# A change to a kernel

A Trainium2 kernel in raw Bass. Each change is traced through the code before it is run; then its result is given, and at the end why.

## The inputs

From the reference program:

~~~python
kernel_name = 'mk_gnn_preln_d2_gnn_r16_a24de4'
~~~

The reference program's inputs, by name, type and shape:

~~~text
x: float32 [6250, 256]
src: int32 [100000]
dst: int32 [100000]
L0_gnn_W0_self: float32 [256, 256]
L0_gnn_W0_neigh: float32 [256, 256]
L0_gnn_b0: float32 [256]
L0_gnn_W1_self: float32 [256, 256]
L0_gnn_W1_neigh: float32 [256, 256]
L0_gnn_b1: float32 [256]
L0_gnn_W2_self: float32 [256, 256]
L0_gnn_W2_neigh: float32 [256, 256]
L0_gnn_b2: float32 [256]
L1_gnn_Wq: float32 [256, 256]
L1_gnn_bq: float32 [256]
L1_gnn_Wk: float32 [256, 256]
L1_gnn_bk: float32 [256]
L1_gnn_Wv: float32 [256, 256]
L1_gnn_bv: float32 [256]
L1_gnn_Wo: float32 [256, 256]
L1_gnn_bo: float32 [256]
L1_gnn_W1: float32 [256, 512]
L1_gnn_b1: float32 [512]
L1_gnn_W2: float32 [512, 256]
L1_gnn_b2: float32 [256]
L1_gnn_bn1_g: float32 [256]
L1_gnn_bn1_b: float32 [256]
L1_gnn_bn2_g: float32 [256]
L1_gnn_bn2_b: float32 [256]
~~~

## The kernel

This version passes the check below. Parts that the changes do not touch are left out, as marked.

~~~python
from contextlib import ExitStack
import concourse.bass as bass
from concourse import mybir
P = 128
ALU = mybir.AluOpType
ACT = mybir.ActivationFunctionType
AX = mybir.AxisListType
F32 = mybir.dt.float32
BF16 = mybir.dt.bfloat16
I32 = mybir.dt.int32
BIG = 1.0e30
EPS = 1e-5
SLOPE = 0.2
HEADS = 8
BJ = 4
BE = P * BJ
SLOTS = 7
AHEAD = 4
CHUNKS = 14
def gnn_kernel(nc, x, src, dst, sage_w, sage_b, Wq, bq, Wk, bk, Wv, bv, Wo, bo, W1, b1, W2, b2,
               bn1_g, bn1_b, bn2_g, bn2_b, out):
    N, D = x.shape
    E = src.shape[0]
    DF = W1.shape[1]
    C = D // HEADS
    KD, KF = D // P, DF // P
    NT = -(-N // P)
    NP = NT * P
    NL = N - (NT - 1) * P
    NB = -(-E // BE)
    EP = NB * BE
    VS = D + HEADS
    AUX = 2 * HEADS + 1
    CB = NB // CHUNKS
    CE = CB * BE
    CP = CHUNKS * HEADS
    COLS = NB * BJ
    BT = 4
    BN = BT * P
    BATCHES = NT // BT
    GO = 7
    ROUNDS = NB // SLOTS
    assert NB % SLOTS == 0 and NB % CHUNKS == 0 and KD == 2 and CP <= P
    assert NT % GO == 0 and BATCHES % 2 == 0 and NT - BATCHES * BT == 1
    def dram(name, shape, dt=F32):
        return nc.dram_tensor(name, shape, dt, kind="Internal").ap()
# ... lines 47 to 49 left out
    hln_dram = dram("hln_dram", (NT, P, D))
    vs_table = dram("vs_table", (NP, VS))
# ... lines 52 to 54 left out
    with ExitStack() as ctx:
        def sb(name, shape, dt=F32):
            return ctx.enter_context(nc.sbuf_tensor(name, shape, dt))
        def ps(name, shape):
            return ctx.enter_context(nc.psum_tensor(name, shape, F32))
        def sem(name):
            return ctx.enter_context(nc.semaphore(name))
        hN_words, ring_words = NT * D, SLOTS * BJ * VS
        T = CE + 2
        arena_words = 4 * T + T // 2 + 2 * COLS * HEADS
        arena = sb("arena", [P, arena_words])
        o_late = 2 * T
# ... lines 67 to 82 left out
        o_se = 4 * T + T // 2
        s_src = arena[:, o_se:o_se + COLS * HEADS].rearrange("p (k h) -> p k h", h=HEADS)
        s_dst = arena[:, o_se + COLS * HEADS:o_se + 2 * COLS * HEADS].rearrange("p (k h) -> p k h", h=HEADS)
        aux_e = arena[:, 0:COLS * AUX].rearrange("p (k a) -> p k a", a=AUX)
        assert COLS * AUX <= 2 * T and x_rows_o + 7 * D <= o_se and ring_words <= 2 * COLS * HEADS
        h_cols = arena[:, o_late:o_late + hN_words].rearrange("p (t f n) -> p t f n", f=KD, n=P)
        v_ring = arena[:, o_se:o_se + SLOTS * BJ * (D + AUX)].rearrange("p (s w) -> p s w", w=D + AUX)
        o_f1 = o_late + hN_words
        f1 = arena[:, o_f1:o_f1 + 2 * KF * BN].rearrange("p (i m n) -> p i m n", i=2, m=KF)
        assert o_f1 + 2 * KF * BN <= o_se
        o_late_w = o_se + SLOTS * BJ * (D + AUX)
        w_o = arena[:, o_late_w:o_late_w + KD * D].rearrange("p (k d) -> p k d", k=KD)
        w_1 = arena[:, o_late_w + KD * D:o_late_w + KD * (D + DF)].rearrange("p (k d) -> p k d", k=KD)
        w_2 = arena[:, o_late_w + KD * (D + DF):o_late_w + KD * (D + DF) + KF * D].rearrange("p (k d) -> p k d", k=KF)
        assert o_late_w + KD * (D + DF) + KF * D <= arena_words
        b_sage = sb("b_sage", [1, 3, D])
        b_qkv = arena[:, x_rows_o:x_rows_o + 3 * D]
        cols = sb("cols", [P, 5 * KD + KF + KD])
        ident = sb("ident", [P, P])
# ... lines 102 to 105 left out
        iota_t = sb("iota_t", [P, P])
# ... lines 107 to 120 left out
        mean, h_self, x_tile = (tiles3[:, i * D:(i + 1) * D] for i in range(3))
# ... lines 122 to 124 left out
        small = sb("small", [P, 64])
# ... lines 126 to 132 left out
        agg, dense, dense2, aux_ps = (banks[:, i, :] for i in (0, 2, 3, 4))
# ... lines 134 to 139 left out
        def col(name, k):
            return cols[:, col_of[name][0] + k:col_of[name][0] + k + 1]
# ... lines 142 to 149 left out
        WALK = 9
        block = ctx.enter_context(nc.Block())
        def wait(eng, semaphore, value):
            if not isinstance(value, int) or value > 0:
                eng.wait_ge(semaphore, value)
        def first_and_rest(eng, n, body):
            body(0)
            with eng.Fori(1, n) as t:
                body(t)
        def pipeline(eng, n, depth, step):
            for t in range(depth):
                step(t)
            with eng.Fori(depth, n) as t:
                step(t)
            for t in range(n, n + depth):
                step(t)
        def there(t):
            return not isinstance(t, int) or 0 <= t < NT
        def apart(eng):
            eng.sem_inc(passed, 1)
# ... lines 170 to 180 left out
        CONSTS = 16 * len(setup_dmas)
# ... lines 182 to 196 left out
        def setup_scalar(act):
            for to, of in setup_dmas:
                act.dma_start(to, of).then_inc(const_in, 16)
# ... lines 200 to 214 left out
        NCONST = 11
        def setup_vector(dve):
# ... lines 217 to 220 left out
            def link(ins):
                step[0] += 1
                ins.then_inc(walk_made, 1)
                dve.wait_ge(walk_made, step[0])
# ... lines 225 to 233 left out
            NI = NB + SLOTS
# ... lines 235 to 245 left out
        WALKED = WALK + 1
# ... lines 247 to 256 left out
        G = 7
        def norm_x_sync(sp):
            sp.wait_ge(walk_made, WALKED)
            xt = x[0:(NT - 1) * P, :].rearrange("(t p) d -> p t d", p=P)
            for g in range(0, NT - 1, 12):
                sp.dma_start(h_nodes[:, g:g + 12, :], xt[:, g:g + 12, :]).then_inc(ln_loaded, 16)
            sp.wait_ge(pad_zero, 1)
            sp.dma_start(h_nodes[0:NL, NT - 1, :], x[(NT - 1) * P:N, :]).then_inc(ln_loaded, 16)
            sp.wait_ge(ln_loaded, 16 * ((NT - 1) // 12 + 1))
            sp.dma_start(x_pad.rearrange("t p d -> p t d"), h_nodes[:, :, :]).then_inc(x_padded, 16)
        def rstd_and_shift(dve, var_sem, sqrt_sem, fold_sem):
            dve.tensor_scalar(rstd[:], bn2[:, :, 1], EPS, None, ALU.add).then_inc(var_sem, 1)
            dve.wait_ge(sqrt_sem, 1)
            dve.reciprocal(rstd[:], rstd[:]).then_inc(fold_sem, 1)
            dve.wait_ge(fold_sem, 1)
            dve.scalar_tensor_tensor(shift[:], bn2[:, :, 0], -1.0, rstd[:], ALU.mult, ALU.mult).then_inc(fold_sem, 1)
        def norm_x_vector(dve):
            dve.wait_ge(walk_made, WALKED)
            dve.memset(h_nodes[:, NT - 1, :], 0.0).then_inc(pad_zero, 1)
            dve.wait_ge(ln_loaded, 16 * ((NT - 1) // 12 + 1))
            with dve.Fori(0, NT) as t:
                dve.bn_stats(bn6[:, 0, t, :], h_nodes[:, t, :]).then_inc(ln_stats, 1)
            dve.wait_ge(ln_stats, NT)
            for t in range(NT):
                dve.bn_aggr(bn2[:, t, :], bn6[:, 0, t, :]).then_inc(ln_aggr, 1)
            dve.wait_ge(ln_aggr, NT)
            rstd_and_shift(dve, ln_var, ln_sqrt, ln_fold)
        def norm_x_scalar(act):
            act.wait_ge(ln_var, 1)
            act.activation(rstd[:], rstd[:], ACT.Sqrt).then_inc(ln_sqrt, 1)
            act.wait_ge(ln_fold, 2)
            act.wait_ge(x_padded, 16)
            with act.Fori(0, NT) as t:
                act.activation(h_nodes[:, t, :], h_nodes[:, t, :], ACT.Relu,
                               bias=shift[:, bass.ds(t, 1)], scale=rstd[:, bass.ds(t, 1)]).then_inc(ln_done, 1)
                act.wait_ge(ln_done, t + 1)
                act.dma_start(tables[0].rearrange("(t p) d -> t p d", p=P)[t], h_nodes[:, t, :]).then_inc(stored0, 16)
        PAIRS = NB + NT - 1
        TOTAL = dict(staged=ROUNDS + 1, slots_free=AHEAD + NB, rows_ready=NB, onehot_used=BJ * PAIRS,
                     onehot_made=BJ * PAIRS, base_moved=NT, agg_done=NT, deg=2 * NT, mean_made=NT, self_made=NT,
                     turned=NT, lhs_made=NT, out_done=NT, h_made=NT, stored=16 * NT, landed=16 * BJ * ROUNDS)
        W = {n: sem(n) for n in TOTAL if n != "landed"}
# ... lines 299 to 301 left out
        def since(name, w, v):
            return v + w * TOTAL[name]
        def gathers(pool, w, table, width, may_fill):
            IR = SLOTS * BJ
            def stage_indices(first, half):
                pool.tensor_copy(idx[:, half, :], src_e[:, bass.ds(first, IR)]).then_inc(W["staged"], 1)
# ... lines 308 to 310 left out
            def rounds(i2):
                for half in range(2):
                    i = i2 * 2 + half
                    pool.wait_ge(W["staged"], since("staged", w, i + 1))
                    for s in range(SLOTS):
                        may_fill(i, s)
                        apart(pool)
                        for j in range(BJ):
                            k = s * BJ + j
                            pool.indirect_dma_start(ring[:, k, 0:width], None, table,
                                                    bass.IndirectOffsetOnAxis(idx[:, half, k:k + 1], 0)).then_inc(landed[s], 16)
                    stage_indices((i + 1) * IR, 1 - half)
            first_and_rest(pool, ROUNDS // 2, rounds)
        def pairs_of(eng, i):
            return eng.value_load(need[0:1, bass.ds(i, 1)], min_val=0, max_val=BJ * (NB + NT + 1))
        def relay(sp, w):
            sp.sem_inc(W["slots_free"], AHEAD)
            with sp.Fori(0, ROUNDS) as i:
                for s in range(SLOTS):
                    sp.wait_ge(W["onehot_used"], since("onehot_used", w, pairs_of(sp, i * SLOTS + s + AHEAD)))
                    sp.sem_inc(W["slots_free"], 1)
                    sp.wait_ge(landed[s], since("landed", w, (i + 1) * (16 * BJ)))
                    sp.sem_inc(W["rows_ready"], 1)
        def span(eng, t):
            b0 = eng.value_load(tile_block[0:1, bass.ds(t, 1)], min_val=0, max_val=NB - 1)
            b1 = eng.value_load(tile_block[0:1, bass.ds(t + 1, 1)], min_val=0, max_val=NB - 1)
            return b0, b1
        def onehots(dve, w, t):
            dve.tensor_scalar(iota_t[:], iota_n[:], tile_base[:, bass.ds(t, 1)], None, ALU.add).then_inc(W["base_moved"], 1)
            dve.wait_ge(W["base_moved"], since("base_moved", min(w, 3), t + 1))
            b0, b1 = span(dve, t)
            with dve.Fori(b0, b1 + 1) as b:
                for j in range(BJ):
                    dve.wait_ge(W["onehot_used"], since("onehot_used", w, (b + t) * BJ + j + 1))
                    dve.tensor_scalar(onehot[:, j, :], iota_t[:], dst_e[:, bass.ds(b * BJ + j, 1)], None,
                                      ALU.is_equal).then_inc(W["onehot_made"], 1)
        def sage_gpsimd(pool, l):
            pool.wait_ge(*((stored0, 16 * NT) if l == 0 else (W["stored"], l * TOTAL["stored"])))
            pool.wait_ge(consts_made, NCONST)
            def may_fill(i, s):
                pool.wait_ge(W["slots_free"], since("slots_free", l, i * SLOTS + s + 1))
            gathers(pool, l, tables[l], D, may_fill)
        def sage_sync(sp, l):
            relay(sp, l)
        def sage_tensor(pe, l):
# ... lines 356 to 361 left out
            def tile(t):
                b0, b1 = span(pe, t)
                wait(pe, W["mean_made"], since("mean_made", l, t))
                pe.matmul(agg[:, 0:D + 1], zero_l[:], zero_r[:, 0:D + 1], start=True, stop=False)
                with pe.Fori(b0, b1 + 1) as b:
                    pe.wait_ge(W["rows_ready"], since("rows_ready", l, b + 1))
                    for j in range(BJ):
                        pe.wait_ge(W["onehot_made"], since("onehot_made", l, (b + t) * BJ + j + 1))
                        pe.matmul(agg[:, 0:D + 1], onehot[:, j, :], ring[:, (b % SLOTS) * BJ + j, 0:D + 1],
                                  start=False, stop=False).then_inc(W["onehot_used"], 1)
                pe.matmul(agg[:, 0:D + 1], zero_l[:], zero_r[:, 0:D + 1], start=False, stop=True).then_inc(W["agg_done"], 1)
                wait(pe, W["lhs_made"], since("lhs_made", l, t))
                pe.wait_ge(W["self_made"], since("self_made", l, t + 1))
                for k in range(KD):
                    pe.transpose(tp[:, KD + k, :], h_self[:, k * P:(k + 1) * P], ident[:])
                pe.wait_ge(W["mean_made"], since("mean_made", l, t + 1))
                for k in range(KD):
                    last = pe.transpose(tp[:, k, :], mean[:, k * P:(k + 1) * P], ident[:])
                last.then_inc(W["turned"], 1)
                wait(pe, W["h_made"], since("h_made", l, t))
                pe.matmul(dense[:, 0:D], ones_row[:], b_sage[0:1, l, :], start=True, stop=False)
                pe.wait_ge(W["lhs_made"], since("lhs_made", l, t + 1))
                for k in range(2 * KD):
                    last = pe.matmul(dense[:, 0:D], lhs[:, k, :], w_sage[:, l, k, :], start=False, stop=k == 2 * KD - 1)
                last.then_inc(W["out_done"], 1)
            first_and_rest(pe, NT, tile)
        def sage_vector(dve, l):
            def tile(t):
                onehots(dve, l, t)
                dve.wait_ge(W["agg_done"], since("agg_done", l, t + 1))
                dve.tensor_scalar(small[:, 0:1], agg[:, D:D + 1], 1.0, None, ALU.max).then_inc(W["deg"], 1)
                dve.wait_ge(W["deg"], since("deg", l, 2 * t + 1))
                dve.reciprocal(small[:, 1:2], small[:, 0:1]).then_inc(W["deg"], 1)
                dve.wait_ge(W["deg"], since("deg", l, 2 * t + 2))
                wait(dve, W["turned"], since("turned", l, t))
                dve.tensor_scalar(mean[:], agg[:, 0:D], small[:, 1:2], None, ALU.mult).then_inc(W["mean_made"], 1)
                if l == 2:
                    dve.wait_ge(x_in, 16 * t + 16)
                    dve.wait_ge(W["out_done"], since("out_done", l, t + 1))
                    dve.tensor_tensor(h_nodes[:, t, :], dense[:, 0:D], x_tile[:], ALU.add).then_inc(W["h_made"], 1)
                    dve.wait_ge(W["h_made"], since("h_made", l, t + 1))
                    dve.bn_stats(bn6[:, 0, t, :], h_nodes[:, t, :]).then_inc(x1_stats, 1)
            first_and_rest(dve, NT, tile)
        def sage_scalar(act, l):
            def tile(t):
                wait(act, W["turned"], since("turned", l, t))
                act.activation(h_self[:], h_nodes[:, t, :], ACT.Copy).then_inc(W["self_made"], 1)
                if l == 2:
                    wait(act, W["h_made"], since("h_made", l, t))
                    act.dma_start(x_tile[:], x_pad[t]).then_inc(x_in, 16)
                act.wait_ge(W["turned"], since("turned", l, t + 1))
                wait(act, W["out_done"], since("out_done", l, t))
                act.activation(lhs[:], tp[:], ACT.Copy).then_inc(W["lhs_made"], 1)
                act.wait_ge(W["out_done"], since("out_done", l, t + 1))
                if l < 2:
                    apart(act)
                    act.activation(h_nodes[:, t, :], dense[:, 0:D], ACT.Relu).then_inc(W["h_made"], 1)
                act.wait_ge(W["h_made"], since("h_made", l, t + 1))
                to = tables[l + 1].rearrange("(t p) d -> t p d", p=P)[t] if l < 2 else x1_dram[t]
                act.dma_start(to, h_nodes[:, t, :]).then_inc(W["stored"], 16)
            first_and_rest(act, NT, tile)
        Q = {n: sem(f"q_{n}") for n in ("aggr", "var", "sqrt", "fold", "h_made", "turned", "lhs_made", "out_done",
                                        "taken", "step", "s_made", "hln_out", "vs_out")}
        def project_vector(dve):
# ... lines 426 to 430 left out
            def tile(t):
                dve.wait_ge(Q["out_done"], t + 1)
                dve.tensor_tensor(qk[:], dense[:], b_qkv[:, 0:2 * D], ALU.add).then_inc(Q["step"], 1)
                wait(dve, Q["vs_out"], 16 * t)
                dve.tensor_tensor(vs_tile[:, 0:D], dense2[:, 0:D], b_qkv[:, 2 * D:3 * D], ALU.add).then_inc(Q["taken"], 1)
                dve.wait_ge(Q["step"], t * 4 + 1)
                dve.tensor_tensor(qk[:, 0:D], qk[:, 0:D], qk[:, D:2 * D], ALU.mult).then_inc(Q["step"], 1)
                dve.wait_ge(Q["step"], t * 4 + 2)
                dve.tensor_reduce(small[:, 8:8 + HEADS], qk[:, 0:D].rearrange("p (h c) -> p h c", h=HEADS), AX.X,
                                  ALU.add).then_inc(Q["step"], 1)
                dve.wait_ge(Q["step"], t * 4 + 3)
                dve.tensor_scalar(s_node[:, t, :], small[:, 8:8 + HEADS], float(C) ** -0.5, None, ALU.mult).then_inc(Q["step"], 1)
                dve.wait_ge(Q["step"], t * 4 + 4)
                apart(dve)
                dve.tensor_copy(vs_tile[:, D:VS], s_node[:, t, :]).then_inc(Q["s_made"], 1)
            first_and_rest(dve, NT, tile)
        def project_scalar(act):
# ... lines 448 to 450 left out
            def tile(t):
                wait(act, Q["turned"], t)
                wait(act, Q["hln_out"], 16 * t)
                act.activation(h_self[:], h_nodes[:, t, :], ACT.Relu, bias=shift[:, bass.ds(t, 1)],
                               scale=rstd[:, bass.ds(t, 1)]).then_inc(Q["h_made"], 1)
                act.wait_ge(Q["h_made"], t + 1)
                act.dma_start(hln_dram[t], h_self[:]).then_inc(Q["hln_out"], 16)
                act.wait_ge(Q["turned"], t + 1)
                wait(act, Q["out_done"], t)
                act.activation(lhs[:, 0:KD, :], tp[:, 0:KD, :], ACT.Copy).then_inc(Q["lhs_made"], 1)
            first_and_rest(act, NT, tile)
            act.wait_ge(Q["hln_out"], 16 * NT)
        def project_sync(sp):
            with sp.Fori(0, NT) as t:
                sp.wait_ge(Q["s_made"], t + 1)
                sp.dma_start(vs_table.rearrange("(t p) d -> t p d", p=P)[t], vs_tile[:]).then_inc(Q["vs_out"], 16)
        def project_tensor(pe):
            def tile(t):
                pe.wait_ge(Q["h_made"], t + 1)
                wait(pe, Q["lhs_made"], t)
                for k in range(KD):
                    last = pe.transpose(tp[:, k, :], h_self[:, k * P:(k + 1) * P], ident[:])
                last.then_inc(Q["turned"], 1)
                pe.wait_ge(Q["lhs_made"], t + 1)
                wait(pe, Q["taken"], t)
                for k in range(KD):
                    pe.matmul(dense[:], lhs[:, k, :], w_qkv[:, k, 0:2 * D], start=k == 0, stop=k == KD - 1)
                for k in range(KD):
                    last = pe.matmul(dense2[:, 0:D], lhs[:, k, :], w_qkv[:, k, 2 * D:3 * D], start=k == 0, stop=k == KD - 1)
                last.then_inc(Q["out_done"], 1)
            first_and_rest(pe, NT, tile)
        A = {n: sem(f"a_{n}") for n in ("s_taken", "zeroed", "sd_added",
# ... lines 483 to 485 left out
        VS_DONE = 16 * NT
        def gather_values_gpsimd(pool):
            pool.wait_ge(Q["vs_out"], VS_DONE)
            def may_fill(i, s):
                wait(pool, a_stored[s], i * 16)
                pool.wait_ge(A["s_taken"], i * SLOTS + s + 1)
            gathers(pool, 3, vs_table, VS, may_fill)
        def gather_values_sync(sp):
            def one_round(i):
                for s in range(SLOTS):
                    b = i * SLOTS + s
                    sp.wait_ge(W["onehot_used"], since("onehot_used", 3, pairs_of(sp, b)))
                    sp.dma_start(dst_b[:, s, :], dst_ext[0:1, bass.ds(b * BE + 1, BE)].broadcast_to([P, BE])).then_inc(sp_in[s], 16)
                    if s > 0 or not isinstance(i, int):
                        sp.wait_ge(sp_in[s - 1], (i + 1) * 16 if s > 0 else i * 16)
                        sp.sem_inc(A["dst_ready"], 1)
                    sp.wait_ge(landed[s], since("landed", 3, (i + 1) * (16 * BJ)))
                    sp.dma_start(v_edges[b].rearrange("p (j d) -> p j d", d=D),
                                 ring[:, s * BJ:(s + 1) * BJ, 0:D]).then_inc(a_stored[s], 16)
# ... lines 505 to 507 left out
        def gather_values_scalar(act):
            act.sem_inc(A["s_taken"], SLOTS)
            with act.Fori(0, ROUNDS) as i:
                for s in range(SLOTS):
                    act.wait_ge(landed[s], since("landed", 3, (i + 1) * (16 * BJ)))
                    act.activation(s_src[:, bass.ds((i * SLOTS + s) * BJ, BJ), :], ring[:, s * BJ:(s + 1) * BJ, D:VS],
                                   ACT.Copy).then_inc(A["s_taken"], 1)
# ... lines 515 to 532 left out
        def gather_values_tensor(pe):
            pe.wait_ge(Q["step"], 4 * NT)
            with pe.Fori(0, NT) as t:
                b0, b1 = span(pe, t)
                with pe.Fori(b0, b1 + 1) as b:
                    pe.wait_ge(A["sd_added"], b + t + 1)
                    for j in range(BJ):
                        pe.wait_ge(W["onehot_made"], since("onehot_made", 3, (b + t) * BJ + j + 1))
                        pe.matmul(aux_ps[:, j * HEADS:(j + 1) * HEADS], onehot[:, j, :], s_node[:, t, :],
                                  start=True, stop=True, skip_group_check=True).then_inc(W["onehot_used"], 1)
        B = {n: sem(f"b_{n}") for n in ("loaded", "step", "turned", "taken", "alpha", "keep", "scan", "row", "rowps",
                                        "colps", "max_made", "back", "back_taken", "args", "exps", "aux_made")}
        BG = CB
        def softmax_sync(sp):
            sp.wait_ge(A["s_taken"], SLOTS + NB)
            for s in range(SLOTS):
                sp.wait_ge(a_stored[s], 16 * ROUNDS)
            for c in range(CHUNKS):
                sp.dma_start(dst_t[c * HEADS:(c + 1) * HEADS, 0:T],
                             dst_ext[0:1, c * CE:c * CE + T].broadcast_to([HEADS, T])).then_inc(B["loaded"], 16)
            sp.dma_start(dst_i[:].rearrange("p (b j) -> p b j", j=BJ),
                         dst_ext[0:1, 0:EP].rearrange("a (b p j) -> (a p) b j", p=P, j=BJ)).then_inc(B["loaded"], 16)
# ... lines 555 to 576 left out
        def softmax_scalar(act):
            for g in range(BG):
                act.wait_ge(B["turned"], g + 1)
                act.activation(alpha_t[:, g * BE:(g + 1) * BE].rearrange("q (p j) -> q p j", j=BJ),
                               tp[0:CP, :, :].rearrange("q j p -> q p j"), ACT.Copy).then_inc(B["taken"], 1)
            for g in range(BG):
                act.wait_ge(B["back"], g + 1)
                to = max_e.rearrange("p (c k) h -> p k c h", c=CHUNKS)[:, g * BJ:(g + 1) * BJ]
                act.activation(to, dense[:, 0:BJ * CP].rearrange("p (j c h) -> p j c h", j=BJ, h=HEADS), ACT.Copy).then_inc(B["back_taken"], 1)
            act.wait_ge(B["args"], 1)
            act.activation(aux_e[:, :, 0:HEADS], s_src[:], ACT.Exp).then_inc(B["exps"], 1)
            act.wait_ge(B["args"], 2)
            act.activation(aux_e[:, :, HEADS:2 * HEADS], s_dst[:], ACT.Exp).then_inc(B["exps"], 1)
        def softmax_vector(dve):
            steps = [0]
            def link(ins):
                steps[0] += 1
                ins.then_inc(B["step"], 1)
                dve.wait_ge(B["step"], steps[0])
# ... lines 596 to 612 left out
            for d in range(2):
# ... lines 614 to 621 left out
                link(dve.tensor_copy(ccol[0:CP, 2:3], in_edge))
                dve.tensor_tensor(ccol[0:CP, 1:2], in_edge, same, ALU.add).then_inc(B["scan"], 1)
                dve.wait_ge(B["rowps"], d + 1)
                link(dve.tensor_copy(crow[0:1, 0:3, :].rearrange("a k (h c) -> a k h c", h=HEADS),
# ... lines 626 to 639 left out
            dve.wait_ge(B["back_taken"], BG)
            link(dve.tensor_tensor(max_e[:], max_e[:], s_dst[:], ALU.max))
            dve.tensor_tensor(s_src[:], s_src[:], max_e[:], ALU.subtract).then_inc(B["args"], 1)
            dve.tensor_tensor(s_dst[:], s_dst[:], max_e[:], ALU.subtract).then_inc(B["args"], 1)
            link(dve.tensor_tensor(aux_e[:, :, 2 * HEADS], dst_i[:], dst_e[:], ALU.is_lt))
            dve.wait_ge(B["exps"], 2)
            own = aux_e[:, :, HEADS:2 * HEADS]
            dve.tensor_tensor(own, own, aux_e[:, :, 2 * HEADS:AUX].broadcast_to([P, COLS, HEADS]),
                              ALU.mult).then_inc(B["aux_made"], 1)
        C2 = {n: sem(f"c_{n}") for n in ("aux_there", "rows_ready", "agg_done", "step", "attn_made", "v_in", "hln_in",
                                         "turned", "lhs_made", "out_done", "h_made", "stats")}
        late_in = sem("late_in")
        def weigh_sync(sp):
            sp.wait_ge(B["exps"], 2)
            for to, of in ((w_o, Wo), (w_1, W1), (w_2, W2)):
                sp.dma_start(to, of.rearrange("(k p) n -> p k n", p=P)).then_inc(late_in, 16)
            with sp.Fori(0, ROUNDS) as i:
                for s in range(SLOTS):
                    b = i * SLOTS + s
                    sp.wait_ge(W["onehot_used"], since("onehot_used", 4, pairs_of(sp, b)))
                    sp.dma_start(v_ring[:, s * BJ:(s + 1) * BJ, 0:D],
                                 v_edges[b].rearrange("p (j d) -> p j d", d=D)).then_inc(sp_in[s], 16)
        def weigh_gpsimd(pool):
            pool.wait_ge(B["aux_made"], 1)
            with pool.Fori(0, ROUNDS) as i:
                for s in range(SLOTS):
                    pool.wait_ge(sp_in[s], (i + 1) * 16 + 16 * ROUNDS)
                    apart(pool)
                    of_b = bass.ds((i * SLOTS + s) * BJ, BJ)
                    pool.tensor_copy(v_ring[:, s * BJ:(s + 1) * BJ, D:D + AUX], aux_e[:, of_b, :]).then_inc(C2["aux_there"], 1)
                    v = v_ring[:, s * BJ:(s + 1) * BJ, 0:D].rearrange("p j (h c) -> p j h c", h=HEADS)
                    w = aux_e[:, of_b, 0:HEADS].rearrange("p j (h o) -> p j h o", o=1)
                    pool.tensor_tensor(v, v, w.broadcast_to([P, BJ, HEADS, C]), ALU.mult).then_inc(C2["rows_ready"], 1)
        def weigh_tensor(pe):
            pe.wait_ge(late_in, 48)
            AW = D + AUX
            def step(t):
                if there(t):
                    b0, b1 = span(pe, t)
                    wait(pe, C2["attn_made"], t)
                    pe.matmul(agg[:, 0:AW], zero_l[:], zero_r[:, 0:AW], start=True, stop=False)
                    with pe.Fori(b0, b1 + 1) as b:
                        pe.wait_ge(C2["aux_there"], b + 1)
                        apart(pe)
                        pe.wait_ge(C2["rows_ready"], b + 1)
                        for j in range(BJ):
                            pe.wait_ge(W["onehot_made"], since("onehot_made", 4, (b + t) * BJ + j + 1))
                            pe.matmul(agg[:, 0:AW], onehot[:, j, :], v_ring[:, (b % SLOTS) * BJ + j, :],
                                      start=False, stop=False).then_inc(W["onehot_used"], 1)
                    pe.matmul(agg[:, 0:AW], zero_l[:], zero_r[:, 0:AW], start=False, stop=True).then_inc(C2["agg_done"], 1)
                if there(t - 1):
                    pe.wait_ge(C2["attn_made"], t)
                    wait(pe, C2["lhs_made"], t - 1)
                    for k in range(KD):
                        last = pe.transpose(tp[:, k, :], mean[:, k * P:(k + 1) * P], ident[:])
                    last.then_inc(C2["turned"], 1)
                if there(t - 2):
                    pe.wait_ge(C2["lhs_made"], t - 1)
                    wait(pe, C2["h_made"], KD * (t - 2))
                    pe.wait_ge(C2["hln_in"], 16 * (t - 1))
                    for f in range(KD):
                        fs = slice(f * P, (f + 1) * P)
                        for k in range(KD):
                            pe.matmul(dense[:, fs], w_o[:, k, fs], lhs[:, k, :], start=k == 0, stop=False)
                        last = pe.matmul(dense[:, fs], h_self[:, fs], ident[:], start=False, stop=True)
                    last.then_inc(C2["out_done"], 1)
            pipeline(pe, NT, 2, step)
        def weigh_vector(dve):
            missing, own, den = small[:, 0:1], small[:, 8:16], small[:, 16:24]
            def heads(a):
                return a.rearrange("p (h c) -> p h c", h=HEADS)
            def spread(a):
                return a.rearrange("p (h o) -> p h o", o=1).broadcast_to([P, HEADS, C])
            def tile_step(t):
                if there(t):
                    onehots(dve, 4, t)
                    dve.wait_ge(C2["agg_done"], t + 1)
                    k = 6
                    step = C2["step"]
                    dve.tensor_scalar(missing, agg[:, D + 2 * HEADS:D + AUX], -1.0, 1.0, ALU.mult, ALU.add).then_inc(step, 1)
                    dve.wait_ge(step, t * k + 1)
                    dve.tensor_scalar(own, agg[:, D + HEADS:D + 2 * HEADS], missing, None, ALU.add).then_inc(step, 1)
                    dve.wait_ge(step, t * k + 2)
                    dve.tensor_tensor(den, agg[:, D:D + HEADS], own, ALU.add).then_inc(step, 1)
                    dve.wait_ge(step, t * k + 3)
                    dve.reciprocal(den, den).then_inc(step, 1)
                    dve.wait_ge(C2["v_in"], 16 * t + 16)
                    dve.tensor_tensor(heads(x_tile[:]), heads(x_tile[:]), spread(own), ALU.mult).then_inc(step, 1)
                    dve.wait_ge(step, t * k + 5)
                    dve.tensor_tensor(x_tile[:], x_tile[:], agg[:, 0:D], ALU.add).then_inc(step, 1)
                    dve.wait_ge(step, t * k + 6)
                    wait(dve, C2["turned"], t)
                    dve.tensor_tensor(heads(mean[:]), heads(x_tile[:]), spread(den), ALU.mult).then_inc(C2["attn_made"], 1)
                if there(t - 3):
                    dve.wait_ge(C2["h_made"], KD * (t - 2))
                    apart(dve)
                    tile_stats(dve, t - 3, C2["stats"])
            pipeline(dve, NT, 3, tile_step)
        def tile_stats(dve, t, done):
            nodes = NL if isinstance(t, int) and t == NT - 1 else P
            for f in range(KD):
                dve.bn_stats(bn6[:, f, t, :], h_cols[:, t, f, 0:nodes]).then_inc(done, 1)
        def weigh_scalar(act):
            def step(t):
                if there(t):
                    wait(act, C2["attn_made"], t)
                    act.dma_start(x_tile[:], vs_table.rearrange("(t p) d -> t p d", p=P)[t, :, 0:D]).then_inc(C2["v_in"], 16)
                if there(t - 1):
                    wait(act, C2["out_done"], t - 1)
                    act.dma_start(h_self[:], hln_dram[t - 1]).then_inc(C2["hln_in"], 16)
                    act.wait_ge(C2["turned"], t)
                    act.activation(lhs[:, 0:KD, :], tp[:, 0:KD, :], ACT.Copy).then_inc(C2["lhs_made"], 1)
                if there(t - 2):
                    act.wait_ge(C2["out_done"], t - 1)
                    apart(act)
                    for f in range(KD):
                        act.activation(h_cols[:, t - 2, f, :], dense[:, f * P:(f + 1) * P], ACT.Identity,
                                       bias=col("bo", f)).then_inc(C2["h_made"], 1)
            pipeline(act, NT, 2, step)
        F = {n: sem(f"f_{n}") for n in ("step", "var", "root", "hb_made", "f1_done", "f1_taken", "z_done", "z_made",
                                        "stats2", "x1_in", "zs_made", "turned", "o_made", "o_out")}
        scale, bias, var = (lambda f, i=i: small[:, 32 + 8 * f + i:33 + 8 * f + i] for i in (3, 4, 2))
        FOLD_STEPS = 5 * KD
        def fold_norm(dve, w, gname, bname):
            n = w * FOLD_STEPS
            for f in range(KD):
                mv = small[:, 32 + 8 * f:34 + 8 * f]
                dve.bn_aggr(mv, bn6[:, f, :, :].rearrange("p t s -> p (t s)")).then_inc(F["step"], 1)
                n += 1
                dve.wait_ge(F["step"], n)
                dve.tensor_scalar(var(f), mv[:, 1:2], EPS, None, ALU.add).then_inc(F["var"], 1)
            dve.wait_ge(F["root"], KD * (w + 1))
            for ins in (lambda f: dve.reciprocal(var(f), var(f)),
# ... lines 773 to 779 left out
        def roots(act, w):
            act.wait_ge(F["var"], KD * (w + 1))
            for f in range(KD):
                act.activation(var(f), var(f), ACT.Sqrt).then_inc(F["root"], 1)
        def batch(i, f):
            if isinstance(i, int) and i == BATCHES:
                return h_cols[:, i * BT:NT, f, :]
            return h_cols[:, bass.ds(i * BT, BT), f, :]
        def nodes_of(i):
            return (NT - BATCHES * BT) * P if isinstance(i, int) and i == BATCHES else BN
        def tiles_of(a, i):
            return a[:, 0:nodes_of(i)].rearrange("p (t n) -> p t n", n=P)
        def feed_forward_vector(dve):
            dve.wait_ge(C2["stats"], KD * NT)
            fold_norm(dve, 0, "g1", "b1n")
            def norm(i):
                for f in range(KD):
                    dve.tensor_scalar(batch(i, f), batch(i, f), scale(f), bias(f), ALU.mult, ALU.add).then_inc(F["hb_made"], 1)
            with dve.Fori(0, BATCHES) as i:
                norm(i)
            norm(BATCHES)
            def residual(i):
                for f in range(KD):
                    dve.wait_ge(F["z_done"], i * KD + f + 1)
                    apart(dve)
                    dve.scalar_tensor_tensor(batch(i, f), tiles_of(banks[:, 4 + f, :], i), col("b2", f), batch(i, f),
                                             ALU.add, ALU.add).then_inc(F["z_made"], 1)
                dve.wait_ge(F["z_made"], (i + 1) * KD)
                apart(dve)
                for t in range(nodes_of(i) // P):
                    tile_stats(dve, i * BT + t, F["stats2"])
# ... lines 811 to 816 left out
            dve.sem_inc(F["step"], 1)
            dve.wait_ge(F["x1_in"], 16 * NT // GO)
            for g in range(NT // GO):
                dve.wait_ge(F["turned"], g + 1)
                x1_g = h_nodes[:, g * GO:(g + 1) * GO, :].rearrange("p t d -> p (t d)")
                dve.tensor_tensor(x1_g, x1_g, turned_bank(g)[:, 0:GO * D], ALU.add).then_inc(F["o_made"], 1)
        def turned_bank(g):
            return banks[:, g % 2 * 4:g % 2 * 4 + 4, :].rearrange("p k n -> p (k n)")
        def feed_forward_tensor(pe):
            def first(i, half):
                for m in range(KF):
                    wait(pe, F["f1_taken"], KF * (i - 1) + m + 1)
                    for k in range(KD):
                        if m == 0:
                            pe.wait_ge(F["hb_made"], i * KD + k + 1)
                        last = pe.matmul(banks[:, m, 0:nodes_of(i)], w_1[:, k, m * P:(m + 1) * P], batch(i, k),
                                         start=k == 0, stop=k == KD - 1)
                    last.then_inc(F["f1_done"], 1)
            def second(i, half):
                for f in range(KD):
                    wait(pe, F["z_made"], KD * (i - 1) + f + 1)
                    for m in range(KF):
                        if f == 0:
                            pe.wait_ge(F["f1_taken"], i * KF + m + 1)
                        last = pe.matmul(banks[:, 4 + f, 0:nodes_of(i)], w_2[:, m, f * P:(f + 1) * P],
                                         f1[:, half, m, 0:nodes_of(i)], start=m == 0, stop=m == KF - 1)
                    last.then_inc(F["z_done"], 1)
            def two(i2):
                for half in range(2):
                    i = i2 * 2 + half
                    first(i, half)
                    if not (isinstance(i, int) and i == 0):
                        second(i - 1, 1 - half)
# ... lines 850 to 866 left out
            def take(i, half):
                for m in range(KF):
                    act.wait_ge(F["f1_done"], i * KF + m + 1)
                    if m == 0:
                        wait(act, F["z_done"], (i - 1) * KD)
                    act.activation(f1[:, half, m, 0:nodes_of(i)], banks[:, m, 0:nodes_of(i)], ACT.Relu,
                                   bias=col("b1", m)).then_inc(F["f1_taken"], 1)
            def two(i2):
                for half in range(2):
                    take(i2 * 2 + half, half)
# ... lines 877 to 898 left out
        def _(sp):
            setup_sync(sp)
            norm_x_sync(sp)
            for l in range(3):
                sage_sync(sp, l)
            project_sync(sp)
            gather_values_sync(sp)
            softmax_sync(sp)
            weigh_sync(sp)
            feed_forward_sync(sp)
        @block.scalar
        def _(act):
            setup_scalar(act)
            norm_x_scalar(act)
            for l in range(3):
                sage_scalar(act, l)
            project_scalar(act)
            gather_values_scalar(act)
            softmax_scalar(act)
            weigh_scalar(act)
            feed_forward_scalar(act)
        @block.vector
        def _(dve):
            setup_vector(dve)
            norm_x_vector(dve)
            for l in range(3):
                sage_vector(dve, l)
            project_vector(dve)
            gather_values_vector(dve)
            softmax_vector(dve)
            weigh_vector(dve)
            feed_forward_vector(dve)
        @block.tensor
        def _(pe):
            for l in range(3):
                sage_tensor(pe, l)
            project_tensor(pe)
            gather_values_tensor(pe)
            softmax_tensor(pe)
            weigh_tensor(pe)
            feed_forward_tensor(pe)
        @block.gpsimd
        def _(pool):
            setup_gpsimd(pool)
            for l in range(3):
                sage_gpsimd(pool, l)
            gather_values_gpsimd(pool)
            weigh_gpsimd(pool)
_INS = ["x", "src", "dst"] + [f"L0_gnn_{n}" for i in range(3) for n in (f"W{i}_self", f"W{i}_neigh", f"b{i}")] + [
    f"L1_gnn_{n}" for n in ("Wq", "bq", "Wk", "bk", "Wv", "bv", "Wo", "bo", "W1", "b1", "W2", "b2",
                            "bn1_g", "bn1_b", "bn2_g", "bn2_b")]
def kernel(**inputs):
# ... lines 951 to 956 left out
    for name in _INS:
        v = _np.ascontiguousarray(inputs[name])
        arrays[f"in_{name}_dram"] = v
        a[name] = nc.dram_tensor(f"in_{name}_dram", v.shape, _mybir.dt.from_np(v.dtype), kind="ExternalInput").ap()
    out = nc.dram_tensor("out_0_dram", inputs["x"].shape, _mybir.dt.float32, kind="ExternalOutput").ap()
# ... lines 962 to 968 left out
~~~

## The check

Each version is built for the chip and then run in the instruction-level simulator with its race detector on. The run must end, and the outputs must be finite and agree with the reference within bounds. A version can fail by a data race, a semaphore race, a deadlock, NaN or inf, wrong values, a read of memory that it has not written, or a refusal by the build. The simulator fills memory that was never written with NaN and refuses most reads of bytes that still belong to an earlier tile.

## Change 1, to the kernel above

~~~diff
--- before.py
+++ after.py
@@ -89,7 +89,8 @@
         v_ring = arena[:, o_se:o_se + SLOTS * BJ * (D + AUX)].rearrange("p (s w) -> p s w", w=D + AUX)
         o_f1 = o_late + hN_words
         f1 = arena[:, o_f1:o_f1 + 2 * KF * BN].rearrange("p (i m n) -> p i m n", i=2, m=KF)
-        assert o_f1 + 2 * KF * BN <= o_se
+        sums = arena[:, COLS * AUX:COLS * AUX + D + AUX]
+        assert o_f1 + 2 * KF * BN <= o_se and COLS * AUX + D + AUX <= o_late
         o_late_w = o_se + SLOTS * BJ * (D + AUX)
         w_o = arena[:, o_late_w:o_late_w + KD * D].rearrange("p (k d) -> p k d", k=KD)
         w_1 = arena[:, o_late_w + KD * D:o_late_w + KD * (D + DF)].rearrange("p (k d) -> p k d", k=KD)
@@ -335,10 +336,15 @@
             b0 = eng.value_load(tile_block[0:1, bass.ds(t, 1)], min_val=0, max_val=NB - 1)
             b1 = eng.value_load(tile_block[0:1, bass.ds(t + 1, 1)], min_val=0, max_val=NB - 1)
             return b0, b1
-        def onehots(dve, w, t):
+        def base_and_span(dve, w, t):
+            b0, b1 = span(dve, t)
+            if w > 0 or not isinstance(t, int) or t > 0:
+                dve.wait_ge(W["onehot_made"], since("onehot_made", w, (b0 + t) * BJ))
             dve.tensor_scalar(iota_t[:], iota_n[:], tile_base[:, bass.ds(t, 1)], None, ALU.add).then_inc(W["base_moved"], 1)
+            return b0, b1
+        def onehots(dve, w, t, b0, b1):
             dve.wait_ge(W["base_moved"], since("base_moved", min(w, 3), t + 1))
-            b0, b1 = span(dve, t)
+            apart(dve)
             with dve.Fori(b0, b1 + 1) as b:
                 for j in range(BJ):
                     dve.wait_ge(W["onehot_used"], since("onehot_used", w, (b + t) * BJ + j + 1))
@@ -387,7 +393,7 @@
             first_and_rest(pe, NT, tile)
         def sage_vector(dve, l):
             def tile(t):
-                onehots(dve, l, t)
+                onehots(dve, l, t, *base_and_span(dve, l, t))
                 dve.wait_ge(W["agg_done"], since("agg_done", l, t + 1))
                 dve.tensor_scalar(small[:, 0:1], agg[:, D:D + 1], 1.0, None, ALU.max).then_inc(W["deg"], 1)
                 dve.wait_ge(W["deg"], since("deg", l, 2 * t + 1))
@@ -646,7 +652,7 @@
             own = aux_e[:, :, HEADS:2 * HEADS]
             dve.tensor_tensor(own, own, aux_e[:, :, 2 * HEADS:AUX].broadcast_to([P, COLS, HEADS]),
                               ALU.mult).then_inc(B["aux_made"], 1)
-        C2 = {n: sem(f"c_{n}") for n in ("aux_there", "rows_ready", "agg_done", "step", "attn_made", "v_in", "hln_in",
+        C2 = {n: sem(f"c_{n}") for n in ("aux_there", "rows_ready", "agg_done", "agg_taken", "step", "attn_made", "v_in", "hln_in",
                                          "turned", "lhs_made", "out_done", "h_made", "stats")}
         late_in = sem("late_in")
         def weigh_sync(sp):
@@ -676,7 +682,7 @@
             def step(t):
                 if there(t):
                     b0, b1 = span(pe, t)
-                    wait(pe, C2["attn_made"], t)
+                    wait(pe, C2["agg_taken"], t)
                     pe.matmul(agg[:, 0:AW], zero_l[:], zero_r[:, 0:AW], start=True, stop=False)
                     with pe.Fori(b0, b1 + 1) as b:
                         pe.wait_ge(C2["aux_there"], b + 1)
@@ -687,75 +693,85 @@
                             pe.matmul(agg[:, 0:AW], onehot[:, j, :], v_ring[:, (b % SLOTS) * BJ + j, :],
                                       start=False, stop=False).then_inc(W["onehot_used"], 1)
                     pe.matmul(agg[:, 0:AW], zero_l[:], zero_r[:, 0:AW], start=False, stop=True).then_inc(C2["agg_done"], 1)
-                if there(t - 1):
-                    pe.wait_ge(C2["attn_made"], t)
-                    wait(pe, C2["lhs_made"], t - 1)
+                if there(t - 2):
+                    pe.wait_ge(C2["attn_made"], t - 1)
+                    wait(pe, C2["lhs_made"], t - 2)
                     for k in range(KD):
                         last = pe.transpose(tp[:, k, :], mean[:, k * P:(k + 1) * P], ident[:])
                     last.then_inc(C2["turned"], 1)
-                if there(t - 2):
-                    pe.wait_ge(C2["lhs_made"], t - 1)
-                    wait(pe, C2["h_made"], KD * (t - 2))
-                    pe.wait_ge(C2["hln_in"], 16 * (t - 1))
+                if there(t - 3):
+                    pe.wait_ge(C2["lhs_made"], t - 2)
+                    wait(pe, C2["h_made"], KD * (t - 3))
+                    pe.wait_ge(C2["hln_in"], 16 * (t - 2))
                     for f in range(KD):
                         fs = slice(f * P, (f + 1) * P)
                         for k in range(KD):
                             pe.matmul(dense[:, fs], w_o[:, k, fs], lhs[:, k, :], start=k == 0, stop=False)
                         last = pe.matmul(dense[:, fs], h_self[:, fs], ident[:], start=False, stop=True)
                     last.then_inc(C2["out_done"], 1)
-            pipeline(pe, NT, 2, step)
+            pipeline(pe, NT, 3, step)
         def weigh_vector(dve):
-            missing, own, den = small[:, 0:1], small[:, 8:16], small[:, 16:24]
+            own, den = small[:, 8:16], small[:, 16:24]
+            step = C2["step"]
+            STEPS = 5
             def heads(a):
                 return a.rearrange("p (h c) -> p h c", h=HEADS)
             def spread(a):
                 return a.rearrange("p (h o) -> p h o", o=1).broadcast_to([P, HEADS, C])
+            def attention(t):
+                dve.wait_ge(C2["agg_taken"], t + 1)
+                dve.tensor_scalar(own, sums[:, D + HEADS:D + 2 * HEADS], sums[:, D + 2 * HEADS:D + AUX], 1.0,
+                                  ALU.subtract, ALU.add).then_inc(step, 1)
+                dve.wait_ge(step, t * STEPS + 1)
+                dve.tensor_tensor(den, sums[:, D:D + HEADS], own, ALU.add).then_inc(step, 1)
+                dve.wait_ge(C2["v_in"], 16 * t + 16)
+                dve.tensor_tensor(heads(x_tile[:]), heads(x_tile[:]), spread(own), ALU.mult).then_inc(step, 1)
+                dve.wait_ge(step, t * STEPS + 2)
+                dve.reciprocal(den, den).then_inc(step, 1)
+                dve.wait_ge(step, t * STEPS + 4)
+                dve.tensor_tensor(x_tile[:], x_tile[:], sums[:, 0:D], ALU.add).then_inc(step, 1)
+                dve.wait_ge(step, t * STEPS + 5)
+                wait(dve, C2["turned"], t)
+                dve.tensor_tensor(heads(mean[:]), heads(x_tile[:]), spread(den), ALU.mult).then_inc(C2["attn_made"], 1)
             def tile_step(t):
                 if there(t):
-                    onehots(dve, 4, t)
-                    dve.wait_ge(C2["agg_done"], t + 1)
-                    k = 6
-                    step = C2["step"]
-                    dve.tensor_scalar(missing, agg[:, D + 2 * HEADS:D + AUX], -1.0, 1.0, ALU.mult, ALU.add).then_inc(step, 1)
-                    dve.wait_ge(step, t * k + 1)
-                    dve.tensor_scalar(own, agg[:, D + HEADS:D + 2 * HEADS], missing, None, ALU.add).then_inc(step, 1)
-                    dve.wait_ge(step, t * k + 2)
-                    dve.tensor_tensor(den, agg[:, D:D + HEADS], own, ALU.add).then_inc(step, 1)
-                    dve.wait_ge(step, t * k + 3)
-                    dve.reciprocal(den, den).then_inc(step, 1)
-                    dve.wait_ge(C2["v_in"], 16 * t + 16)
-                    dve.tensor_tensor(heads(x_tile[:]), heads(x_tile[:]), spread(own), ALU.mult).then_inc(step, 1)
-                    dve.wait_ge(step, t * k + 5)
-                    dve.tensor_tensor(x_tile[:], x_tile[:], agg[:, 0:D], ALU.add).then_inc(step, 1)
-                    dve.wait_ge(step, t * k + 6)
-                    wait(dve, C2["turned"], t)
-                    dve.tensor_tensor(heads(mean[:]), heads(x_tile[:]), spread(den), ALU.mult).then_inc(C2["attn_made"], 1)
-                if there(t - 3):
-                    dve.wait_ge(C2["h_made"], KD * (t - 2))
+                    b0, b1 = base_and_span(dve, 4, t)
+                if there(t - 2):
+                    attention(t - 2)
+                if there(t):
+                    onehots(dve, 4, t, b0, b1)
+                if there(t - 4):
+                    dve.wait_ge(C2["h_made"], KD * (t - 3))
                     apart(dve)
-                    tile_stats(dve, t - 3, C2["stats"])
-            pipeline(dve, NT, 3, tile_step)
+                    tile_stats(dve, t - 4, C2["stats"])
+            pipeline(dve, NT, 4, tile_step)
         def tile_stats(dve, t, done):
             nodes = NL if isinstance(t, int) and t == NT - 1 else P
             for f in range(KD):
                 dve.bn_stats(bn6[:, f, t, :], h_cols[:, t, f, 0:nodes]).then_inc(done, 1)
         def weigh_scalar(act):
             def step(t):
+                if there(t - 1):
+                    wait(act, C2["attn_made"], t - 1)
+                    act.dma_start(x_tile[:], vs_table.rearrange("(t p) d -> t p d", p=P)[t - 1, :, 0:D]).then_inc(C2["v_in"], 16)
                 if there(t):
                     wait(act, C2["attn_made"], t)
-                    act.dma_start(x_tile[:], vs_table.rearrange("(t p) d -> t p d", p=P)[t, :, 0:D]).then_inc(C2["v_in"], 16)
-                if there(t - 1):
-                    wait(act, C2["out_done"], t - 1)
-                    act.dma_start(h_self[:], hln_dram[t - 1]).then_inc(C2["hln_in"], 16)
-                    act.wait_ge(C2["turned"], t)
+                    if not isinstance(t, int):
+                        apart(act)
+                    act.wait_ge(C2["agg_done"], t + 1)
+                    act.activation(sums, agg[:, 0:D + AUX], ACT.Copy).then_inc(C2["agg_taken"], 1)
+                if there(t - 2):
+                    wait(act, C2["out_done"], t - 2)
+                    act.dma_start(h_self[:], hln_dram[t - 2]).then_inc(C2["hln_in"], 16)
+                    act.wait_ge(C2["turned"], t - 1)
                     act.activation(lhs[:, 0:KD, :], tp[:, 0:KD, :], ACT.Copy).then_inc(C2["lhs_made"], 1)
-                if there(t - 2):
-                    act.wait_ge(C2["out_done"], t - 1)
+                if there(t - 3):
+                    act.wait_ge(C2["out_done"], t - 2)
                     apart(act)
                     for f in range(KD):
-                        act.activation(h_cols[:, t - 2, f, :], dense[:, f * P:(f + 1) * P], ACT.Identity,
+                        act.activation(h_cols[:, t - 3, f, :], dense[:, f * P:(f + 1) * P], ACT.Identity,
                                        bias=col("bo", f)).then_inc(C2["h_made"], 1)
-            pipeline(act, NT, 2, step)
+            pipeline(act, NT, 3, step)
         F = {n: sem(f"f_{n}") for n in ("step", "var", "root", "hb_made", "f1_done", "f1_taken", "z_done", "z_made",
                                         "stats2", "x1_in", "zs_made", "turned", "o_made", "o_out")}
         scale, bias, var = (lambda f, i=i: small[:, 32 + 8 * f + i:33 + 8 * f + i] for i in (3, 4, 2))
~~~

### Trace

1. Hunks in order.
 - `sums`: new arena view, words `COLS*AUX` to `COLS*AUX+D+AUX`, asserted below `o_late`.
 - `onehots` is split. `base_and_span` loads the span, waits on `onehot_made` and writes `iota_t`; `onehots` takes `b0, b1` and gains an `apart`.
 - `sage_vector` uses the pair.
 - `C2` gains `agg_taken`.
 - `weigh_tensor`: `agg` reuse gated by `agg_taken`, transposes lag 2, dense lags 3, depth 3.
 - `weigh_vector`: `attention(t-2)` works from `sums`, five steps instead of six, stats lag 4, depth 4.
 - `weigh_scalar`: copies `agg` to `sums`; `x_tile` load lags 1, `h_self`/`lhs` lag 2, `h_cols` lags 3.

2. Does `sums` fit? D=256 and AUX=17, so it is 273 words. `COLS*AUX` is 68·NB; `o_late` is 2T = 2(512·NB/14+2), about 73.1·NB+4. The gap needs NB of 53 or more. The existing `assert o_f1 + 2 * KF * BN <= o_se` demands 2.5T >= NT·256 + 2·KF·512. NT divides by 7, and NT-1 divides by 8, so NT is at least 49 and T is above 5000, hence NB is at least 140. The gap is then at least 720 words. The assert holds, and the arena does not grow.

3. Who else touches those words? `aux_e` ends exactly at `COLS*AUX`; `h_cols` starts at `o_late`; `v_ring` and the late weights start at `o_se` or later. Softmax views in lines 67 to 82 are left out. The first `sums` write waits for `agg_done` 1, which needs `aux_there`, which needs `aux_made` from the end of `softmax_vector`; that came after `back_taken` and the exps. Softmax use of the region is therefore behind it. The offset of `h_nodes` and the feed-forward loads into it are partly left out; printed lines show no overlap with a live `sums`.

4. Is there a stale caller of `onehots`? `gather_values_vector` is left out. However, `since("base_moved", min(w, 3), ...)` makes pass 4 count only three earlier passes of NT, so pass 3 does not increment `base_moved` and cannot call `onehots`. The new signature meets only the two edited callers.

5. `iota_t` write-after-read. Tile t-1 ends with `onehot_made` at (b1(t-1)+t)·BJ, and b1(t-1) is `tile_block[t]` = b0(t), so the wait (b0+t)·BJ is exactly its last compare. Pass 4, tile 0: 4·TOTAL + b0·BJ. A pass ends at BJ·(NB-1+NT) = BJ·PAIRS, the TOTAL, and b0 is 0 there, as the PE waits of the same form need. Reachable. The `base_moved` wait still precedes the compares. The earlier `value_load` reads `tile_block`, made in setup (left out); `norm_x_vector` waits `walk_made` and much later work first.

6. `agg` bank. PE tile t: `wait(pe, C2["agg_taken"], t)`; ACT reads after `agg_done` t+1 and increments on that copy. DVE has no `agg` read left in this phase. No pairing of engines on bank 0 is left unordered.

7. `sums` reuse. ACT tile t first waits `attn_made` >= t, meaning the final op of `attention(t-1)` completed. That op waited step 5, the last read of `sums`. DVE tile t reads after `agg_taken` t+1. The same chain covers `own` and `den`: the next write of either follows `agg_taken`, hence the previous multiply by `spread(den)`.

8. Inside attention, for t=0: own gives 1; wait 1; den add gives 2; x_tile·own gives 3; wait 2; reciprocal gives 4; wait 4; add of sums gives 5; wait 5; mean. Can the third increment satisfy the wait for 2? VectorE is strict FIFO by the Trainium skill's tensor engine page, which also lists its queue as 8 deep, so count 2 is the den add's. Wait 4 covers both the reciprocal and the x_tile product. For t=1 numbers start at 6. Total per tile is 5, matching STEPS.

9. Arithmetic: (own_sum - present)+1 equals own_sum+(1-present). With present 1 it costs a rounding near 6e-8 against a denominator near 1 or more, since `max_e` includes `s_dst`. With present 0, own is 1. The pointer scalar is a [P,1] fp32 SBUF slice, legal. The ACT Copy reads 273 fp32 words of PSUM within one bank and writes SBUF, legal.

10. Other buffers.
 - `x_tile`: the load of t-1 waits `attn_made` t-1, so `attention(t-2)` is finished; the reader waits `v_in` 16t+16.
 - `h_self`: load t-2 waits `out_done` t-2, i.e. dense(t-3); PE waits `hln_in` 16(t-2) for tile t-3. One DMA in flight per semaphore, since each later issue depends on the former's arrival.
 - `tp`: transposes of t-2 wait `lhs_made` t-2, the copy of t-3.
 - `lhs`: overwritten after `out_done` t-2.
 - `dense`: PE waits `h_made` KD(t-3), ACT reads after `out_done` t-2.
 - `mean`: DVE waits `turned` t.

11. Deadlock, middle trip t=10. ACT issues load 9, then waits `attn_made` 10, from `attention(9)` in DVE step 11. That needs DVE step 10 (onehots 10, `h_made` 2·7 from ACT step 9), `agg_taken` 10 from ACT step 9, `v_in` 160 already issued, and `turned` 9 from PE step 10. PE step 10 needs `agg_taken` 10, `attn_made` 9 from DVE step 10, `lhs_made` 8 and `hln_in` 128 from ACT step 9. Nothing there needs the later part of ACT step 10. ACT then gets `agg_done` 11, `out_done` 8 and `turned` 9, all in PE step 10. No cycle.

12. Ends. t=0: ACT skips the load, skips the zero wait, and copies after `agg_done` 1. t=1: load 0, `attn_made` 1 from DVE step 2, which needs onehots 1, PE agg 1 after `agg_taken` 1. Last: ACT step NT issues load NT-1 after `attn_made` NT-1; DVE step NT+1 runs `attention(NT-1)`; PE NT+1 transposes, NT+2 multiplies; ACT NT+2 writes `h_cols` NT-1; DVE NT+3 takes its stats with an int index, so the NL trim applies. `stats` reaches KD·NT.

13. Weighing: the riskiest new access is the ACT write of `sums` two tiles ahead of its reader's old place; `wait(act, C2["attn_made"], t)` closes it, with `agg_taken` for the reader. The residue is the unseen arena views. The forecast is a pass.

Verdict before the run: it passes the check (chance of passing: 86 in 100).

### Result

The version passed the check.

## Why change 1 passed

A near version failed with a data race:

~~~text
RaceCondition: Single-core race (core 0)
WRITE(iota_t) without proper synchronization with prior op READ(iota_t) which is DVE instruction #5403, but this WRITE is only synchronized with DVE instructions through #5399.
Prior Instruction I-2775 : DVE TensorScalarPtr out=[dt.float32@onehot_set+384:[[512, 128], [1, 128]]] in=[dt.float32@iota_t_set:[[128, 128], [1, 128]], dt.float32@dst_e_set:R[DVE_tmp_2780][[784, 128], [1, 1]]] op0=AluOpType.is_equal reverse0=False op1=AluOpType.bypass reverse1=False apply_transpose=False is_tensor_scalar_addr=False is_scalar_tensor_tensor=False is_tensor_tensor_scan=False negate_second_output=False  update:S[onehot_made]++1
[cut]
~~~

From that version to this one:

~~~diff
--- before.py
+++ after.py
@@ -337,9 +337,13 @@
             b1 = eng.value_load(tile_block[0:1, bass.ds(t + 1, 1)], min_val=0, max_val=NB - 1)
             return b0, b1
-        def base_and_span(dve, t):
+        def base_and_span(dve, w, t):
+            b0, b1 = span(dve, t)
+            if w > 0 or not isinstance(t, int) or t > 0:
+                dve.wait_ge(W["onehot_made"], since("onehot_made", w, (b0 + t) * BJ))
             dve.tensor_scalar(iota_t[:], iota_n[:], tile_base[:, bass.ds(t, 1)], None, ALU.add).then_inc(W["base_moved"], 1)
-            return span(dve, t)
+            return b0, b1
         def onehots(dve, w, t, b0, b1):
             dve.wait_ge(W["base_moved"], since("base_moved", min(w, 3), t + 1))
+            apart(dve)
             with dve.Fori(b0, b1 + 1) as b:
                 for j in range(BJ):
@@ -390,5 +394,5 @@
         def sage_vector(dve, l):
             def tile(t):
-                onehots(dve, l, t, *base_and_span(dve, t))
+                onehots(dve, l, t, *base_and_span(dve, l, t))
                 dve.wait_ge(W["agg_done"], since("agg_done", l, t + 1))
                 dve.tensor_scalar(small[:, 0:1], agg[:, D:D + 1], 1.0, None, ALU.max).then_inc(W["deg"], 1)
@@ -732,5 +736,5 @@
             def tile_step(t):
                 if there(t):
-                    b0, b1 = base_and_span(dve, t)
+                    b0, b1 = base_and_span(dve, 4, t)
                 if there(t - 2):
                     attention(t - 2)
~~~

The easiest place to break is `iota_t`. In the last pass `tile_step` calls `base_and_span` for tile t right after tile t-1's compares and, once the pipeline is full, the stats of tile t-5, with no `agg_done` wait on DVE any more.

The new line `dve.wait_ge(W["onehot_made"], since("onehot_made", w, (b0 + t) * BJ))` keeps it right. Tile t-1 ends on block b0(t), so its last compare brings the count to exactly (b0+t)·BJ within the pass, and the rewrite follows every reader.

The near version lacked that wait. Its message names a WRITE of `iota_t` against the `is_equal` READ #5403, ordered only through #5399. The gap of four equals BJ: the last compares had waited on `onehot_used` only for the slot used four compares earlier. The message names no pass; likely it is the last one, since `sage_vector` waits for `agg_done` between tiles. The deciding rule, from the message, is that the checker wants synchronization even between two DVE instructions, when one writes what the other reads. The effect of the near version on a chip was not run; the added `apart(dve)` was not run separately.

The handover through `sums` holds by `wait(act, C2["attn_made"], t)` before the copy and `agg_taken` before the read.

The trace in hindsight. The forecast was right. Step 5 decided it: it derived (b0+t)·BJ as tile t-1's last compare and so closed the race that the near version shows. Step 13 is false in "two tiles ahead of its reader's old place": ACT writes `sums` for tile t in step t, the step of the old reader, and the new reader is in DVE step t+2. It also ranked that access above `iota_t`, which the near run shows to be a real breaking point. Steps 3, 4 and 5 leaned in part on left-out lines (arena views, `gather_values_vector`, `tile_block`); the pass settles those doubts for the simulator only.

To carry over. When a change moves the rewrite of a shared operand out from behind a cross-engine wait, count the semaphore at its last reader, same engine included, and check that the new wait covers that reader.
